# A change to a kernel

A Trainium2 kernel in raw Bass. Each change is traced through the code before it is run; then its result is given, and at the end why.

## The inputs

From the reference program:

~~~python
kernel_name = 'mk_seq_postln_d4_jaxref_r8_6b11e8'
~~~

The reference program's inputs, by name, type and shape:

~~~text
L0_attn_x: float32 [4, 512, 128]
L0_attn_time_decay: float32 [128, 1]
L0_attn_time_first: float32 [128, 1]
L0_attn_time_mix: float32 [1, 1, 128]
L0_attn_Wk: float32 [128, 128]
L0_attn_Wv: float32 [128, 128]
L0_attn_Wr: float32 [128, 128]
L0_attn_Wo: float32 [128, 128]
L0_ffn_W: float32 [8, 128, 128]
L0_ffn_b: float32 [8, 128]
L0_ffn_logits: float32 [8]
L0_ffn_u: float32 [8]
L1_attn_Wq: float32 [8, 8]
L1_attn_Wk: float32 [8, 8]
L1_attn_Wv: float32 [8, 8]
L1_attn_W_out: float32 [128, 128]
L1_attn_b_out: float32 [128]
L1_ffn_gate_w: float32 [8, 128]
L1_ffn_gate_b: float32 [8]
L1_ffn_w1: float32 [8, 128, 176]
L1_ffn_b1: float32 [8, 176]
L1_ffn_w3: float32 [8, 128, 176]
L1_ffn_b3: float32 [8, 176]
L1_ffn_w2: float32 [8, 176, 128]
L1_ffn_b2: float32 [8, 128]
L1_ffn_sw1: float32 [128, 176]
L1_ffn_sb1: float32 [176]
L1_ffn_sw3: float32 [128, 176]
L1_ffn_sb3: float32 [176]
L1_ffn_sw2: float32 [176, 128]
L1_ffn_sb2: float32 [128]
L2_attn_wq: float32 [128, 128]
L2_attn_wk: float32 [128, 128]
L2_attn_wv: float32 [128, 128]
L2_attn_wo: float32 [128, 128]
L2_ffn_ln1_w: float32 [128]
L2_ffn_ln2_w: float32 [128]
L2_ffn_wqkv: float32 [192, 128]
L2_ffn_wo: float32 [128, 128]
L2_ffn_gate_w: float32 [8, 128]
L2_ffn_w13: float32 [8, 512, 128]
L2_ffn_w2: float32 [8, 128, 256]
L3_attn_Wq: float32 [128, 128]
L3_attn_bq: float32 [128]
L3_attn_Wk: float32 [128, 32]
L3_attn_bk: float32 [32]
L3_attn_Wv: float32 [128, 32]
L3_attn_bv: float32 [32]
L3_attn_Wo: float32 [128, 128]
L3_attn_bo: float32 [128]
L3_attn_slopes: float32 [16]
L3_ffn_ln1_g: float32 [128]
L3_ffn_ln1_b: float32 [128]
L3_ffn_w1: float32 [512, 128]
L3_ffn_b1: float32 [512]
L3_ffn_ln2_g: float32 [512]
L3_ffn_ln2_b: float32 [512]
L3_ffn_w2: float32 [128, 512]
L3_ffn_b2: float32 [128]
~~~

## The kernel

This version passes the check below. Parts that the changes do not touch are left out, as marked.

~~~python
from contextlib import ExitStack
import numpy as np
import concourse.bass as bass
from concourse import mybir
F32 = mybir.dt.float32
BF16 = mybir.dt.bfloat16
ALU = mybir.AluOpType
ACT = mybir.ActivationFunctionType
AX_X = mybir.AxisListType.X
AX_XY = mybir.AxisListType.XY
P = 128
NB = 4
T = 512
NT = T // P
H = 16
HD = P // H
GH = 4
NG = H // GH
PARTS = 3
STACK = HD * PARTS * PARTS
# ... lines 21 to 33 left out
NORM_BASE = [sum(NB * len(NORMS[q]) for q in range(p)) for p in range(9)]
LAYERS = [
    dict(phase=L1_ATTN, kv=H, scale=P ** -0.5, causal=False, rope=None, alibi=False),
    dict(phase=L2_ATTN, kv=H, scale=HD ** -0.5, causal=True, rope=0, alibi=False),
    dict(phase=L2_GQA, kv=NG, scale=HD ** -0.5, causal=True, rope=1, alibi=False),
    dict(phase=L3_ATTN, kv=NG, scale=1.0, causal=True, rope=None, alibi=True),
]
PREP_USES = [5 if c["rope"] is not None else 3 for c in LAYERS]
PREP_BASE = [sum(NB * n for n in PREP_USES[:i]) for i in range(4)]
CHAINS = [(0,), (1, 2), (3,)]
_WHOLE = [(t, [j]) for t in range(NT) for j in range(GH)]
_CAUSAL = [(t, [j]) for t in range(2) for j in range(GH)] + [(2, [0, 1]), (2, [2, 3]), (3, [0, 1, 2, 3])]
ST_ITEMS = [_CAUSAL if c["causal"] else _WHOLE for c in LAYERS]
S_ITEMS = [[(NT - 1 - t, js) for t, js in _CAUSAL] if c["causal"] else _WHOLE for c in LAYERS]
NI = [len(x) for x in S_ITEMS]
ITEM_BASE = [sum(NB * NG * n for n in NI[:i]) for i in range(4)]
# ... lines 50 to 55 left out
def kt_end(L, kt):
    return max(i for i, (t, _) in enumerate(ST_ITEMS[L]) if t == kt) + 1
def neighbours(L, b, g):
    chain = next(c for c in CHAINS if L in c)
    at = chain.index(L)
    before = chain[at - 1] if at else None
    after = chain[at + 1] if at + 1 < len(chain) else None
    is_first, is_last = isinstance(b, int) and b == 0, isinstance(b, int) and b == NB - 1
    last_block = None if is_first and before is None else (before, NB - 1) if is_first else (L, b - 1)
    next_block = None if is_last and after is None else (after, 0) if is_last else (L, b + 1)
    prev = (L, b, g - 1) if g else last_block and (*last_block, NG - 1)
    follow = (L, b, g + 1) if g < NG - 1 else next_block and (*next_block, 0)
    ahead = (L, b, g + 2) if g < 2 else next_block and (*next_block, g - 2)
    return prev, follow, ahead, next_block if g == 0 else None, last_block
NORM_BESIDE, LINEAR_SUM_BESIDE, LINEAR_NORM_BESIDE = 1, 6, 8
XT_BESIDE, LINEAR_BESIDE, LINEAR_XT_BESIDE = 3, 4, 11
SHIFT_BESIDE = 7
AFTER = {L1_MOE: 1, L2_MOE: 3}
PE_START = {L1_MOE: {0: 0, 1: 1, 2: 2, 3: 3, 4: 4}, L2_MOE: {0: 0, 1: 1, 2: 2}}
DVE_START = {L1_MOE: {0: 0, 1: 1, 2: 2, 3: 3}, L2_MOE: {3: 2}}
ACT_START = {L1_MOE: {5: ["v"], 6: ["q0"], 7: ["q1"], 8: ["k0"], 9: ["k1"]}, L2_MOE: {1: ["q"], 2: ["k"], 6: ["q1"], 8: ["k1"]}}
PE_PREP = {True: {0: 0, 2: 1, 4: 2, 6: 3, 8: 4}, False: {0: 0, 2: 1, 4: 2}}
DVE_PREP = {True: {0: 0, 2: 1, 4: 2, 6: 3}, False: {5: 2}}
# ... lines 79 to 84 stand in the diff
EARLIER = dict(norm=(2, 1), stats2=(2, 1), norm2=(2, 3), xt=(2, 6), out=(2, 7))
GATED_FIRST = NB - 1
LOGITS_AT, GATES_AT = {2: 0, 4: 1, 9: 2}, 9
GATES_T_AT = {5: 0, 7: 1, 9: 2}
TERNARY_ABS_AT, TERNARY_SUM_AT, TERNARY_AT, SLOPES_AT = (2, 0), (2, 1), (2, 8), (3, 12)
LATE_LOGITS_AT, LATE_GATES_AT, LATE_T_AT = 8, 9, 11
GATED_BY = {0: L1_MOE, 2: L2_MOE}
BEFORE = {L1_MOE: 0, L2_MOE: 2}
MOE_CHUNKS = {L1_MOE: 13, L2_MOE: 16}
MOE_BASE = {L1_MOE: 0, L2_MOE: NB * 13}
W_COLS, _at = {}, 0
for _n, _w in [("l0_k", P), ("l0_v", P), ("l0_r", P), ("l0_o", P), ("l1_out", P),
               ("l2_q", P), ("l2_qs", P), ("l2_k", P), ("l2_ks", P), ("l2_v", P), ("l2_o", P),
               ("g_q", P), ("g_qs", P), ("g_k", 32), ("g_ks", 32), ("g_v", 32), ("g_o", P),
               ("l3_q", P), ("l3_k", 32), ("l3_v", 32), ("l3_o", P), ("l1_gate", E), ("l2_gate", E)]:
    W_COLS[_n] = (_at, _at + _w)
    _at += _w
# ... lines 102 to 136 left out
def at_least(eng, sem, count):
    if isinstance(count, int) and count <= 0:
        return
    eng.wait_ge(sem, count)
def build(nc, d):
    ctx = ExitStack()
    with ctx:
        def sb(name, shape, dt=F32):
            return ctx.enter_context(nc.sbuf_tensor(name, shape, dt))
        def sem(name):
            return ctx.enter_context(nc.semaphore(name))
# ... lines 148 to 158 left out
        identb = sb("identb", [P, P], BF16)
        maskb = sb("maskb", [P, P], BF16)
# ... lines 161 to 174 left out
        QS = sb("QS", [P, H, T], BF16)
        KS = sb("KS", [P, H, T], BF16)
        PQ = sb("PQ", [P, PARTS, T], BF16)
        PK = sb("PK", [P, PARTS, T], BF16)
        QF = sb("QF", [P, T])
        KF = sb("KF", [P, T])
# ... lines 181 to 186 left out
        PT = [sb(f"PT{i}", [P, GH, T]) for i in range(2)]
        M = [sb(f"M{i}", [P, NT * GH]) for i in range(2)]
        MR = sb("MR", [P, NT * GH])
        MS = [sb(f"MS{i}", [P, NT, PARTS, GH], BF16) for i in range(2)]
        MSB = [sb(f"MSB{i}", [PARTS * GH, T], BF16) for i in range(2)]
        OT = sb("OT", [P, T])
        OR = sb("OR", [P, NT * GH])
# ... lines 194 to 217 left out
        GWP = sb("GWP", [P, NB * NT, PARTS, NGATE], BF16)
        rev = sb("rev", [P, E])
        sel0 = sb("sel0", [P, 12, E])
        A1 = [PT[0][:, 0, :], PT[0][:, 1, :]]
        U1 = [PT[0][:, 2, :], PT[0][:, 3, :]]
        S1 = [sb(f"S1{i}", [P, T])[:, :] for i in range(2)]
        H1 = [PT[1][:, i, :] for i in range(NT)] + [sb("H4", [P, T])[:, :]]
        XM0, XM, KM, KE = (PT[0][:, i, :] for i in range(4))
        SG, KV, RWKV = (PT[1][:, i, :] for i in range(3))
        cols0 = sb("cols0", [P, 4])
        HG = PT[0]
        HT2 = PT[1]
# ... lines 230 to 235 left out
        LD_1 = 16 * (4 + 3 * H + 4)
        ld_c, ld_w0 = sem("load_first"), sem("load_l0_weights")
        ld_x, ld_0, ld_w, ld_1, ld_m1, ld_m2, ld_f = (sem("load_" + n) for n in
                                                      ("x", "l0", "weights", "l1", "moe1", "moe2", "ffn"))
        pool_const = sem("pool_const")
        pool_passed, pe_passed = sem("pool_passed"), sem("pe_passed")
        y_ready, y_added, var_ready, rstd_ready, normed, x_saved, xt_ready, xt_evac, out_done = (sem(n) for n in (
            "pe_y", "dve_y_added", "dve_var", "pool_rstd", "dve_normed", "pool_x_saved", "pe_xt", "act_xt", "dma_out"))
        z_sem, z2_sem, sel_ready, xm0_ready, xm_ready, kvr_ready, km_ready, ke_ready, rwkv_ready, y0_done = (sem(n) for n in (
            "act_z", "dve_z", "dve_sel", "pool_xm0", "dve_xm", "pe_kvr", "dve_km", "act_ke", "dve_rwkv", "pe_l0_done"))
        c0a, c0b, sg_ready = sem("act_cols0"), sem("dve_cols0"), sem("act_sigmoid")
        kv_ready = sem("dve_kv")
        (proj_ready, prep_evac, parts_ready, parts_stored, v_placed, s_ready, max_done, m_split, mt_ready, m_evac,
         st_ready, exp_done, pv_done, o_evac, ot_ready, o_normed, ao_ready, ao_evac, xts_ready, alibi_rows) = (sem(n) for n in (
             "pe_proj", "prep_evac", "pool_parts", "dma_parts", "pool_v", "pe_scores", "dve_max", "dve_shift",
             "pe_shift", "act_shift", "pe_scores_t", "act_exp", "pe_pv", "act_o", "pe_o_t", "dve_o", "pe_ao", "act_ao",
             "pool_xts", "dma_alibi"))
# ... lines 253 to 258 stand in the diff
         h_ready, yc_done) = (sem(n) for n in (
             "pe_logits", "dve_gmax", "act_gexp", "dve_gates", "pe_gates_t", "act_gates_t", "pool_rwb", "pe_ab", "act_a", "dve_u",
             "act_silu", "dve_h", "pe_chunk"))
        (qs_ready, qm_ready, fu_ready, fb_ready, fg_ready, fv_ready, fr_ready, fn_ready, ft_ready, ft_evac) = (sem(n) for n in (
            "dve_absum", "pe_absum", "pe_up", "dve_up", "act_gelu", "dve_fvar", "pool_frstd", "dve_fnorm", "pe_ft", "act_ft"))
        scr_q = nc.dram_tensor("scr_q", [H * STACK * T], BF16, kind="Internal").ap().tensor
        scr_k = nc.dram_tensor("scr_k", [H * STACK * T], BF16, kind="Internal").ap().tensor
        def wc(name):
            return WC[:, W_COLS[name][0]:W_COLS[name][1]]
        def cc(name, i=0, rows=P):
            return CC[0:rows, C_COLS[name][0] + i:C_COLS[name][0] + i + 1]
        def rc(name):
            return RC[:, R_COLS[name][0]:R_COLS[name][1]]
        def blk(t, b):
            return t[:, b * T:(b + 1) * T] if isinstance(b, int) else t[:, bass.ds(b * T, T)]
        def tiles(ap, n=NT):
            return ap.rearrange("p (a b) -> p a b", a=n)
        Y = bank[6]
# ... lines 277 to 284 left out
        def prep_uses(L):
            return ["q", "qs", "k", "ks", "v"] if LAYERS[L]["rope"] is not None else ["q", "k", "v"]
        def U(L, b, g):
            return (b + NB * L) * NG + g
        def half(L, b, g):
            return (b + NB * L) * 2 + g // 2
        def item(L, b, g, i=0):
            return (b * NG + g) * NI[L] + (ITEM_BASE[L] + i)
        def sequence(L, unit, Fori):
            for g in range(NG):
                unit(L, 0, g)
            with Fori(1, NB - 1) as b:
                for g in range(NG):
                    unit(L, b, g)
            for g in range(NG):
                unit(L, NB - 1, g)
        def xt_bank(p, b):
            here = p in (L1_ATTN, L2_ATTN, L2_GQA, L3_ATTN) and not (is_last(b) and p != L2_ATTN)
            return bank[6] if here else bank[7]
        def prep_bank(L, b, what):
            if isinstance(b, int) and b == 0 and starts_chain(L):
                return bank[3 + "qkv".index(what)] if L == 0 else bank[7]
            return bank[6]
        def gate_part(p, part):
            return (0 if p == L1_MOE else 2) + part
        def gate_tiles(part):
            return slice(GATED_FIRST * NT, NB * NT) if part else slice(0, GATED_FIRST * NT)
        def starts_chain(L):
            return any(L == c[0] for c in CHAINS)
        def ends_chain(L):
            return any(L == c[-1] for c in CHAINS)
        def q_from(L, t):
            return t * P if LAYERS[L]["causal"] else 0
        def k_to(L, t):
            return (t + 1) * P if LAYERS[L]["causal"] else T
        def kv_slot(L, g, j):
            return g if LAYERS[L]["kv"] == NG else g * GH + j
        @block.sync
        def _(sp):
            xT = d["xT"].rearrange("c (b t) -> c b t", b=NB)
            sp.dma_start(CC[:, :], d["cols"]).then_inc(ld_c, 16)
            sp.dma_start(XTP[:, 0, 1:T + 1], xT[:, 0, :]).then_inc(ld_c, 16)
            sp.dma_start(WC[:, 0:4 * P], d["wpack"][:, 0:4 * P]).then_inc(ld_w0, 16)
            sp.dma_start(RC[:, :], d["rows"].partition_broadcast(P)).then_inc(ld_0, 16)
            sp.dma_start(XTP[:, 1:NB, 1:T + 1], xT[:, 1:NB, :]).then_inc(ld_x, 16)
            sp.dma_start(W0[:, :, :], d["L0_ffn_W"].rearrange("n d e -> d n e")).then_inc(ld_0, 16)
            sp.dma_start(ident[:, :], d["ident"]).then_inc(ld_x, 16)
            sp.dma_start(tiles(X[:, :], NB * NT), d["L0_attn_x"].rearrange("b (t p) c -> p (b t) c", p=P)).then_inc(ld_x, 16)
            sp.dma_start(WC[:, 4 * P:W_TOTAL], d["wpack"][:, 4 * P:W_TOTAL]).then_inc(ld_w, 16)
            sp.dma_start(QS[STACK:P, :, :], d["qpad"]).then_inc(ld_1, 16)
            sp.dma_start(KS[STACK:P, :, :], d["kpad"]).then_inc(ld_1, 16)
            sp.dma_start(identb[:, :], d["identb"]).then_inc(ld_1, 16)
            sp.dma_start(maskb[:, :], d["maskb"]).then_inc(ld_1, 16)
            sp.wait_ge(pool_const, 1)
            for i, n in enumerate(("l1_wq", "l1_wk", "l1_wv")):
                for h in range(H):
                    sp.dma_start(WQKV1[h * HD:(h + 1) * HD, i, h * HD:(h + 1) * HD], d[n]).then_inc(ld_1, 16)
# ... lines 342 to 352 left out
            def store_parts(L, b):
                B = b + NB * L
                nk = LAYERS[L]["kv"] * HD
                for g in range(NG):
                    at_least(sp, stack_landed[g], B * 32)
                at_least(sp, parts_ready, B * 2 + 1)
                for j in range(PARTS):
                    sp.dma_start(bass.AP(tensor=scr_q, offset=j * T, ap=[[9 * T, P], [3 * T, 3], [1, T]]),
                                 PQ[:, :, :]).then_inc(parts_stored, 16)
                at_least(sp, parts_ready, B * 2 + 2)
                for i in range(PARTS):
                    sp.dma_start(bass.AP(tensor=scr_k, offset=3 * i * T, ap=[[9 * T, nk], [T, 3], [1, T]]),
                                 PK[0:nk, :, :]).then_inc(parts_stored, 16)
                at_least(sp, parts_stored, (B + 1) * 96)
            def load_stack(L, b, g):
                if not (L == 0 and isinstance(b, int) and b == 0):
                    if isinstance(b, int) and b == 0:
                        sp.wait_ge(st_ready, item(L - 1, NB - 1, g, NI[L - 1]))
                    else:
                        sp.wait_ge(st_ready, item(L, b - 1, g, NI[L]))
                sp.dma_start(QS[0:STACK, g * GH:(g + 1) * GH, :],
                             bass.AP(tensor=scr_q, offset=g * GH * STACK * T, ap=[[T, STACK], [STACK * T, GH], [1, T]])
                             ).then_inc(stack_landed[g], 16)
                n = GH if LAYERS[L]["kv"] == H else 1
                sp.dma_start(KS[0:STACK, g * n:(g + 1) * n, :],
                             bass.AP(tensor=scr_k, offset=g * n * STACK * T, ap=[[T, STACK], [STACK * T, n], [1, T]])
                             ).then_inc(stack_landed[g], 16)
            def load_shift(L, b, g):
                at_least(sp, m_evac, U(L, b, g) + 1)
                for i in range(PARTS):
                    sp.dma_start(QS[ROWS_SHIFT + i:ROWS_SHIFT + i + 1, g * GH:(g + 1) * GH, :],
                                 MSB[g % 2][i * GH:(i + 1) * GH, :]).then_inc(shift_landed[g % 2], 16)
            def attention_sp(L):
                if LAYERS[L]["alibi"]:
                    sp.wait_ge(slope_ready, 1)
                    sp.wait_ge(st_ready, ITEM_BASE[L])
                    for i in range(PARTS):
                        for k in range(2):
                            r = STACK + 2 * i + k
                            sp.dma_start(QS[r:r + 1, :, :], slope_w[:, i, :]).then_inc(alibi_rows, 16)
                    sp.dma_start(KS[STACK:STACK + ALIBI, 0:NG, :], d["kpos"]).then_inc(alibi_rows, 16)
# ... lines 394 to 398 left out
                def unit(L, b, g):
                    prev, follow, ahead, prep, end = neighbours(L, b, g)
# ... lines 401 to 404 left out
                    if prep:
                        store_parts(*prep)
                        load_stack(*prep, 0)
                    elif g >= 2 and ahead:
                        load_stack(ahead[0], ahead[1], g - 1)
# ... lines 410 to 424 left out
        def _(pool):
            g = nc.gpsimd
            def wait(sem, count):
                at_least(pool, sem, count)
                if not isinstance(count, int):
                    pool.sem_inc(pool_passed, 1)
# ... lines 431 to 434 left out
            g.iota(rev[:, :], pattern=[[-1, E]], base=E, channel_multiplier=0, allow_small_or_imprecise_dtypes=True)
# ... lines 436 to 448 left out
            g.memset(VA[:, :, :, HD:HD + 1], 1.0)
            g.memset(RWT[:, :], 0.0).then_inc(pool_const, 1)
            pool.drain()
            def rstd(idx, eps):
                wait(var_ready, idx + 1)
# ... lines 454 to 456 left out
            def post_root(p, b):
                n0 = norm_index(p, b)
                if p == L2_GQA:
                    wait(var_ready, n0 + 1)
                    g.tensor_copy(blk(X1, b), YB[:, :, :].rearrange("p a b -> p (a b)")).then_inc(x_saved, 1)
                rstd(n0, LN_EPS)
            def post_save(p, b):
                pi = post_index(p, b)
                n0 = norm_index(p, b)
                if p in (L2_GQA, LAST):
                    return
                wait(normed, pi + 1) if len(NORMS[p]) == 1 else wait(var_ready, n0 + 2)
                if p in NEXT_BIAS:
                    if p == L0_MIX:
                        wait(sel_ready, 1)
                    bias = NEXT_BIAS[p]()
                    g.tensor_tensor(tiles(blk(X, b)), N1[:, :, :], bias.rearrange("p (a b) -> p a b", a=1).to_broadcast([P, NT, P]),
                                    ALU.add).then_inc(x_saved, 1)
                else:
                    g.tensor_copy(blk(X, b), N1[:, :, :].rearrange("p a b -> p (a b)")).then_inc(x_saved, 1)
                if len(NORMS[p]) == 2:
                    rstd(n0 + 1, LN_EPS)
            def post(p, b):
                post_root(p, b)
                post_save(p, b)
            def layer0_pool(b):
                if not is_last(b):
                    if is_first(b):
                        pool.wait_ge(ld_x, 48)
                    shifted(b + 1)
                if not is_first(b):
                    post(L0_MIX, b - 1)
# ... lines 489 to 513 stand in the diff
                wait(prep_evac, (b + 1) * PREP_USES[L] + PREP_BASE[L])
                wait(pv_done, (U(L, b, gg) - 3) * NT)
                g.tensor_copy(VA[:, :, gg * n:(gg + 1) * n, 0:HD],
                              VST[:, :, gg * n * HD:(gg + 1) * n * HD].rearrange("p t (h e) -> p t h e", e=HD)
                              ).then_inc(v_placed, 1)
            def shift(L, b, gg):
                m = M[gg % 2][:, :].rearrange("p (t j) -> p t j", j=GH)
                r = MR[:, :].rearrange("p (t j) -> p t j", j=GH)
                to = MS[gg % 2]
                wait(max_done, item(L, b, gg, NI[L]))
                wait(mt_ready, U(L, b, gg) - 1)
                g.tensor_copy(to[:, :, 0, :], m)
                pool.drain()
                g.tensor_tensor(r, m, to[:, :, 0, :], ALU.subtract)
                pool.drain()
                g.tensor_copy(to[:, :, 1, :], r)
                pool.drain()
                g.tensor_tensor(to[:, :, 2, :], r, to[:, :, 1, :], ALU.subtract).then_inc(m_split, 1)
            def start_pool(L):
                if L:
                    prep_pool(L, 0)
                for gg in range(3):
                    place_v(L, 0, gg)
            def attention_pool(L):
                p = LAYERS[L]["phase"]
                if starts_chain(L):
                    shift(L, 0, 0)
# ... lines 541 to 559 stand in the diff
            def moe_pool(p):
                def body(b):
                    if p == L1_MOE:
                        wait(gt_evac, b * 2 + 2)
                        wait(y_ready, b + NB * p)
                        g.tensor_copy(RWB[:, :], blk(RW9, b)).then_inc(rwb_ready, 1)
                    if not is_first(b):
                        post(p, b - 1)
                post(LAYERS[BEFORE[p]]["phase"], NB - 1)
                for_blocks(pool, body)
                start_pool(AFTER[p])
                post(p, NB - 1)
            for_inner_blocks(pool, layer0_pool)
            post(L0_MIX, NB - 1)
            post(L0_LINEAR, NB - 1)
            start_pool(0)
            attention_pool(0)
            moe_pool(L1_MOE)
# ... lines 578 to 581 left out
            def ffn_pool(b):
                wait(fv_ready, b + 1)
# ... lines 584 to 590 left out
        def _(act):
            a = nc.scalar
            def xt_out(p, b):
# ... lines 594 to 598 left out
                elif p == L2_GQA:
                    i = a.activation(dst, src, ACT.Copy, scale=cc("ln2_w"))
                elif p == L3_ATTN:
# ... lines 602 to 617 left out
            def layer0_act(b):
# ... lines 619 to 622 left out
                if not is_first(b):
                    xt_out(L0_MIX, b - 1)
                    if is_last(b):
                        for what in ("q", "k", "v", "q1", "k1"):
                            prep_act(0, 0, what)
                    xt_out(L0_LINEAR, b - 1)
            def prep_act(L, b, what):
                c = LAYERS[L]
                B = b + NB * L
                base = b * PREP_USES[L] + PREP_BASE[L]
                nk = c["kv"] * HD
                rope = c["rope"] is not None
                i = 0 if what[0] == "q" else 1
                f, parts, n = ((QF, PQ, P), (KF, PK, nk))[i]
                if what == "xts" and isinstance(b, int):
                    return
                if what == "xts":
                    act.wait_ge(xt_evac, post_index(c["phase"] - 1, b) + 1)
                    at_least(act, proj_ready, base)
                    a.activation(XTS[:, :], blk(XT, b), ACT.Copy).then_inc(xts_ready, 1)
                elif what == "v":
                    if c["alibi"]:
                        return
                    act.wait_ge(proj_ready, base + PREP_USES[L])
                    at_least(act, v_placed, B * NG)
                    a.activation(VST[:, :, 0:nk], tiles(prep_bank(L, b, "v")[:, :])[:, :, 0:nk], ACT.Copy).then_inc(prep_evac, 1)
                elif what in ("q", "k"):
                    act.wait_ge(proj_ready, base + i + 1)
                    at_least(act, parts_ready, B * 2 - 1 + i)
                    at_least(act, parts_stored, B * 96)
                    if c["alibi"]:
                        k = dict(func=ACT.Identity, scale=HD ** -0.5 if i == 0 else 1.0, bias=bqs[:, :] if i == 0 else cc("bk", rows=n))
                    else:
                        k = dict(func=ACT.Copy)
                    a.activation(parts[0:n, 0, :], prep_bank(L, b, what)[0:n, :], **k).then_inc(cast_done, 1)
                    a.activation(f[0:n, :], prep_bank(L, b, what)[0:n, :], **k).then_inc(prep_evac, 1)
                elif what[1] == "0":
                    act.wait_ge(rotated, b * 2 + (NB * 2 * (L - 1) + i + 1))
                    at_least(act, parts_stored, B * 96)
                    a.activation(parts[0:n, 0, :], f[0:n, :], ACT.Copy).then_inc(cast_done, 1)
                else:
                    act.wait_ge(rest_ready, B * 2 + i + 1)
                    a.activation(parts[0:n, 1, :], RA[0:n, i, :], ACT.Copy).then_inc(cast_done, 1)
            def m_out(L, b, g):
# ... lines 667 to 669 left out
                a.activation(MSB[g % 2][:, :], bank[7][0:PARTS * GH, 0:T // 2].bitcast(BF16), ACT.Copy).then_inc(m_evac, 1)
# ... lines 671 to 673 left out
            def ao_out(L, b):
                B = b + NB * L
                act.wait_ge(ao_ready, B + 1)
                at_least(act, y_ready, b + NB * LAYERS[L]["phase"])
                a.activation(AOT[:, :], bank[6][:, :], ACT.Copy).then_inc(ao_evac, 1)
            def attention_act(L):
                c = LAYERS[L]
                p = c["phase"]
# ... lines 682 to 684 left out
                def unit(L, b, g):
                    u = U(L, b, g)
                    prev, follow, ahead, prep, end = neighbours(L, b, g)
                    for i, (kt, js) in enumerate(ST_ITEMS[L]):
                        q0 = q_from(L, kt)
                        w = T - q0
                        act.wait_ge(st_ready, item(L, b, g, i) + 1)
                        at_least(act, pv_done, u * NT + kt - 1)
                        a.activation(PT[kt % 2][:, js[0]:js[-1] + 1, q0:T],
                                     tiles(bank[st_bank(L, g, i)][:, 0:w * len(js)], len(js)), ACT.Exp,
                                     scale=c["scale"]).then_inc(exp_done, 1)
                        if prep:
                            for what in places[LAYERS[prep[0]]["rope"] is not None].get(i, ()):
                                prep_act(*prep, what)
# ... lines 699 to 704 left out
                        if end and (g, i) == end_at(L, b)["out"]:
                            xt_out(LAYERS[end[0]]["phase"], end[1])
# ... lines 707 to 709 left out
                if ends_chain(L):
                    o_out(L, U(L, NB - 1, NG - 1), NG - 1)
# ... lines 712 to 715 left out
            def moe_act(p):
                L = BEFORE[p]
                n = MOE_CHUNKS[p]
                def body(b):
                    k0 = b * n + MOE_BASE[p]
                    for c in range(n):
# ... lines 722 to 730 left out
                        if is_first(b):
                            if c == 0:
                                ao_out(L, NB - 1)
                            if c == XT_OUT_AT:
                                xt_out(LAYERS[L]["phase"], NB - 1)
                            if c == LATE_GATES_AT:
                                gate_exp(p, 1)
                        elif c == XT_OUT_AT:
                            xt_out(p, b - 1)
                        if is_last(b):
                            for what in ACT_START[p].get(c, ()):
                                prep_act(AFTER[p], 0, what)
# ... lines 743 to 778 left out
        def _(dve):
# ... lines 780 to 846 left out
            def pick():
# ... lines 848 to 855 left out
                v.scalar_tensor_tensor(sel0[:, 7, :], sel0[:, 6, :], sel0[:, 4, 3:4], rev[:, :], ALU.is_ge, ALU.mult)
# ... lines 857 to 872 left out
            def layer0_dve(b):
# ... lines 874 to 884 left out
                for i, src in enumerate((KV, KE)):
# ... lines 886 to 913 left out
            def prep_dve(L, b, i):
                c = LAYERS[L]
                B = b + NB * L
                base = b * PREP_USES[L] + PREP_BASE[L]
                what = prep_uses(L)[i]
                nk = c["kv"] * HD
                if what == "v":
                    if c["alibi"]:
                        dve.wait_ge(proj_ready, base + i + 1)
                        at_least(dve, v_placed, B * NG)
                        v.tensor_tensor(VST[:, :, 0:nk], tiles(prep_bank(L, b, "v")[:, :])[:, :, 0:nk],
                                        rc("bv").rearrange("p (a b) -> p a b", a=1).to_broadcast([P, NT, nk]), ALU.add).then_inc(prep_evac, 1)
                elif c["rope"] is not None:
                    n, k = (P, 0) if what[0] == "q" else (nk, 1)
                    sw = len(what) == 2
                    dve.wait_ge(proj_ready, base + i + 1)
                    at_least(dve, parts_ready, B * 2 - 1 + k)
                    v.tensor_tensor((RB if sw else RA)[0:n, k, :], prep_bank(L, b, what)[0:n, :], tables[0:n, c["rope"], int(sw), :],
                                    ALU.mult).then_inc(prep_evac, 1)
            def reduce(L, b, g, i):
                t, js = S_ITEMS[L][i]
                kl = k_to(L, t)
                dve.wait_ge(s_ready, item(L, b, g, i) + 1)
                if i == 0:
                    at_least(dve, m_split, U(L, b, g) - 1)
                v.tensor_reduce(M[g % 2][:, t * GH + js[0]:t * GH + js[-1] + 1], tiles(bank[S_ORDER[L][i]][:, 0:kl * len(js)], len(js)),
                                AX_X, ALU.max, negate=True).then_inc(max_done, 1)
            def o_norm(L, b, g, u):
                dve.wait_ge(ot_ready, u + 1)
                o = bank[7][:, :].rearrange("p (t j e) -> p t j e", t=NT, j=GH)
                r = OR[:, :].rearrange("p (t j e) -> p t j e", t=NT, j=GH)
                v.reciprocal(r, o[:, :, :, HD:HD + 1])
                dve.drain()
                v.tensor_tensor(AO[:, :, g * 32:(g + 1) * 32].rearrange("p t (j e) -> p t j e", j=GH), o[:, :, :, 0:HD],
                                r.to_broadcast([P, NT, GH, HD]), ALU.mult).then_inc(o_normed, 1)
            def attention_dve(L):
                c = LAYERS[L]
                p = c["phase"]
# ... lines 952 to 964 left out
                def unit(L, b, g):
                    u = U(L, b, g)
                    prev, follow, ahead, prep, end = neighbours(L, b, g)
                    for i in range(NI[L]):
                        if ahead and i < NI[ahead[0]]:
                            reduce(*ahead, i)
                        if prep:
                            at = DVE_PREP[LAYERS[prep[0]]["rope"] is not None]
                            if i in at:
                                prep_dve(*prep, at[i])
                        if prev and i == O_NORM_AT:
                            o_norm(*prev, u - 1)
                        if end and (g, i) == Y_SUM_AT:
                            post_sum(LAYERS[end[0]]["phase"], end[1])
                        if end and (g, i) == Y_STATS_AT:
                            post_stats(LAYERS[end[0]]["phase"], end[1])
                        if end and (g, i) == end_at(L, b)["norm"]:
                            post_norm(LAYERS[end[0]]["phase"], end[1])
                        if end and (g, i) == end_at(L, b)["stats2"]:
                            post_stats2(LAYERS[end[0]]["phase"], end[1])
                        if end and (g, i) == end_at(L, b)["norm2"]:
                            post_norm2(LAYERS[end[0]]["phase"], end[1])
# ... lines 987 to 999 left out
                if ends_chain(L):
                    o_norm(L, NB - 1, NG - 1, U(L, NB - 1, NG - 1))
            def top(src, onehot, tmp, mx):
# ... lines 1003 to 1006 left out
                v.tensor_tensor(tmp, src, bc(mx), ALU.is_ge)
# ... lines 1008 to 1014 left out
            def gates(p, part):
# ... lines 1016 to 1019 left out
                parts = GWP[:, t, :, :]
# ... lines 1021 to 1054 left out
                v.tensor_copy(parts[:, :, 0, :], gw)
                dve.drain()
                v.tensor_tensor(gwr, gw, parts[:, :, 0, :], ALU.subtract)
                dve.drain()
                v.tensor_copy(parts[:, :, 1, :], gwr)
                dve.drain()
                v.tensor_tensor(parts[:, :, 2, :], gwr, parts[:, :, 1, :], ALU.subtract).then_inc(gw_ready, 1)
            def gates_out(p, b, src, parts=False):
                gi = 0 if p == L1_MOE else 1
                dve.wait_ge(gt_ready, (gi * NB + b) * 2 + (2 if parts else 1))
                if parts:
# ... lines 1066 to 1068 left out
            def moe_dve(p):
                n = MOE_CHUNKS[p]
                before = LAYERS[BEFORE[p]]["phase"]
# ... lines 1072 to 1109 left out
            def ternary():
# ... lines 1111 to 1118 left out
                for i, w in enumerate((FW1[:, :], w2)):
# ... lines 1120 to 1131 left out
            def slopes():
                dve.wait_ge(ld_f, 48)
                v.tensor_scalar(bqs[:, :], cc("bq"), HD ** -0.5, None, ALU.mult)
# ... lines 1135 to 1182 left out
        def _(pe):
            mm = nc.tensor.matmul
# ... lines 1185 to 1195 left out
            def y_out(lhs, w, b, p):
                for i in range(NT):
                    r = mm(Y[:, i * P:(i + 1) * P], lhs[:, i * P:(i + 1) * P], w, start=True, stop=True)
# ... lines 1199 to 1201 left out
            def kvr(b):
# ... lines 1203 to 1205 left out
                for i, n in enumerate(("l0_k", "l0_v", "l0_r")):
                    r = mm(bank[i][:, :], wc(n), XM, start=True, stop=True)
# ... lines 1208 to 1229 left out
            def prep_pe(L, b, i):
                c = LAYERS[L]
                B = b + NB * L
                base = b * PREP_USES[L] + PREP_BASE[L]
                what = prep_uses(L)[i]
                if prep_bank(L, b, what) in bank[6:]:
                    at_least(pe, prep_evac, base + i)
                if i == 0:
                    if prep_bank(L, b, what) is bank[7]:
                        pe.wait_ge(xt_evac, NB * c["phase"] - 2)
                    elif prep_bank(L, b, what) is bank[6]:
                        pe.wait_ge(xt_evac, b + NB * c["phase"] - 2)
                    else:
                        pe.wait_ge(xt_evac, post_index(L0_LINEAR, 0) + 1)
                w = attn_weights(L)[("q", "qs", "k", "ks", "v").index(what)]
                n = w.shape[1]
                if what == "v":
# ... lines 1247 to 1249 left out
                    for t in range(NT):
                        r = mm(prep_bank(L, b, what)[:, t * P:t * P + n], x[:, t * P:(t + 1) * P], w, start=True, stop=True)
                else:
                    if not isinstance(b, int) and n < P:
                        pe.sem_inc(pe_passed, 1)
                    r = mm(prep_bank(L, b, what)[0:n, :], w, blk(XT, b), start=True, stop=True)
                r.then_inc(proj_ready, 1)
            def score(L, b, g, i):
                t, js = S_ITEMS[L][i]
                causal = LAYERS[L]["causal"]
                kl = k_to(L, t)
                if i == 0:
                    pe.wait_ge(stack_landed[g], (b + NB * L + 1) * 32)
                    if LAYERS[L]["alibi"]:
                        pe.wait_ge(alibi_rows, 7 * 16)
                at_least(pe, max_done, item(L, b, g, i) + 1 - s_back(L, i))
                for n, j in enumerate(js):
                    s = bank[S_ORDER[L][i]][:, n * kl:(n + 1) * kl]
                    r = mm(s, QS[0:ROWS_SHIFT, g * GH + j, t * P:(t + 1) * P], KS[0:ROWS_SHIFT, kv_slot(L, g, j), 0:kl],
                           start=True, stop=not causal)
                    if causal:
                        r = mm(s[:, kl - P:kl], identb[:, :], maskb[:, :], start=False, stop=True)
# ... lines 1272 to 1287 stand in the diff
                q0 = q_from(L, kt)
# ... lines 1289 to 1295 stand in the diff
                r.then_inc(pv_done, 1)
            def shift_t(L, b, g):
                w = U(L, b, g)
                pe.wait_ge(m_split, w + 1)
                pe.wait_ge(o_normed, w - 1) if not isinstance(w, int) or w > 1 else None
                to = bank[7][0:PARTS * GH, 0:T // 2].bitcast(BF16)
                for t in range(NT):
                    r = tr(to[:, t * P:(t + 1) * P], MS[g % 2][:, t, :, :].rearrange("p a b -> p (a b)"), identb[:, :])
                r.then_inc(mt_ready, 1)
            def o_t(L, u, shifts, last=False):
                pe.wait_ge(o_evac, u + 1)
                pe.wait_ge(m_evac, shifts)
                if last:
                    pe.wait_ge(o_normed, u + 1)
                for t in range(NT):
                    r = tr(bank[7][:, t * P:(t + 1) * P], OT[:, t * P:(t + 1) * P], ident[:, :])
                r.then_inc(ot_ready, 1)
            def ao_t(L, b, preps):
                pe.wait_ge(o_normed, U(L, b, NG - 1) + 2)
# ... lines 1315 to 1318 left out
            def attention_pe(L):
                c = LAYERS[L]
                p = c["phase"]
# ... lines 1322 to 1339 left out
                def unit(L, b, g):
                    u = U(L, b, g)
                    prev, follow, ahead, prep, end = neighbours(L, b, g)
                    for i in range(NI[L]):
                        score_t(L, b, g, i)
                        if ahead:
                            score(*ahead, i)
                        if prep:
                            at = PE_PREP[LAYERS[prep[0]]["rope"] is not None]
                            if i in at:
                                prep_pe(*prep, at[i])
                        if prev and i == 1:
                            values(*prev, NT - 1)
                        for kt in range(NT - 1):
                            if i == min(kt_end(L, kt) + 1, NI[L] - 1):
                                values(L, b, g, kt)
# ... lines 1356 to 1359 left out
                        if end and g == 0 and i == AO_T_AT:
                            ao_t(*end, PREP_BASE[prep[0]] + (prep[1] + 1) * PREP_USES[prep[0]] if prep else PREP_BASE[L] + NB * PREP_USES[L])
                        if end and (g, i) == Y_AT:
                            pe.wait_ge(ao_evac, end[1] + NB * end[0] + 1)
                            y_out(AOT, attn_weights(end[0])[5], end[1], LAYERS[end[0]]["phase"])
                        if end and (g, i) == end_at(L, b)["xt"]:
                            xt(LAYERS[end[0]]["phase"], end[1], bank[6])
                        if L == 3 and is_last(b) and (g, i) == TERNARY_SUM_AT:
                            pe.wait_ge(qs_ready, 1)
                            pe.wait_ge(max_done, ITEM_BASE[L] + NB * NG * NI[L])
                            mm(bank[5][:, 0:2], ones[:, :], qa[:, 0, 0:2], start=True, stop=True).then_inc(qm_ready, 1)
# ... lines 1371 to 1377 left out
                if ends_chain(L):
                    values(L, NB - 1, NG - 1, NT - 1)
                    o_t(L, U(L, NB - 1, NG - 1), U(L, NB - 1, NG - 1) + 1, True)
            def last_ao(L):
                ao_t(L, NB - 1, NB * PREP_USES[L] + PREP_BASE[L])
            def last_y(L):
                pe.wait_ge(ao_evac, NB * L + NB)
                y_out(AOT, attn_weights(L)[5], NB - 1, LAYERS[L]["phase"])
            def scored(L):
                pe.wait_ge(exp_done, ITEM_BASE[L] + NB * NG * NI[L])
                pe.wait_ge(max_done, ITEM_BASE[L] + NB * NG * NI[L])
            def logits(p, b, to):
                pe.wait_ge(xt_evac, NB * (p - 1) + b + 1)
                first = 0 if b < GATED_FIRST else b
                if b == 0:
                    pe.wait_ge(max_done, ITEM_BASE[BEFORE[p]] + NB * NG * NI[BEFORE[p]])
                for i in range(b * NT, (b + 1) * NT):
                    at = (i - first * NT) * E
                    r = mm(to[:, at:at + E], XT[:, i * P:(i + 1) * P], wc("l1_gate" if p == L1_MOE else "l2_gate"), start=True, stop=True)
                if b >= GATED_FIRST - 1:
                    r.then_inc(lg_ready, 1)
            def gates_t(p, b, to, parts=False):
                gi = 0 if p == L1_MOE else 1
                pe.wait_ge(gw_ready, gate_part(p, b // GATED_FIRST) + 1)
                at_least(pe, gt_evac, (gi * NB + b) * 2 + (1 if parts else 0))
                for i in range(NT):
                    if parts:
                        r = tr(to[0:PARTS * NGATE, 0:T // 2].bitcast(BF16)[:, i * P:(i + 1) * P],
                               GWP[:, b * NT + i, :, :].rearrange("p a b -> p (a b)"), identb[:, :])
# ... lines 1407 to 1409 left out
            def moe_pe(p):
# ... lines 1411 to 1417 left out
                def up(b, c):
# ... lines 1419 to 1421 left out
                    mm(bank[c % 2][:, :], MW1[:, c * P:(c + 1) * P], blk(XT, b), start=True, stop=True)
                    mm(bank[2 + c % 2][:, :], MW3[:, c * P:(c + 1) * P], blk(XT, b), start=True, stop=True)
                    if c == 0 and is_last(b):
                        pe.wait_ge(gt_evac, (gi * NB + NB) * 2)
                    mm(bank[4 + c % 2][:, :], SEL[:, c, :], blk(RWT, b), start=True, stop=True).then_inc(ab_ready, 1)
                def down(b, c):
# ... lines 1428 to 1431 left out
                    for i in range(NT):
                        r = mm(Y[:, i * P:(i + 1) * P], H1[c % NH1[p]][:, i * P:(i + 1) * P], MW2[:, c, :], start=(c == 0 and i == 0),
                               stop=(p == L2_MOE and c == n - 1), skip_group_check=True)
                    r.then_inc(yc_done, 1)
                    if c == n - 1 and p == L1_MOE:
                        pe.wait_ge(rwb_ready, b + 1)
                        for i in range(NT):
                            r = mm(Y[:, i * P:(i + 1) * P], RWB[:, i * P:(i + 1) * P], MB2[:, :], start=False, stop=True, skip_group_check=True)
                        r.then_inc(y_ready, 1)
                    elif c == n - 1:
                        pe.drain().then_inc(y_ready, 1)
                def body(b):
                    first = isinstance(b, int) and b == 0
                    for c in range(n):
# ... lines 1446 to 1450 left out
                        elif c < SUM_AT:
                            pass
                        elif c == SUM_AT + 1:
                            down(b, 0)
                            down(b, 1)
                        elif c > SUM_AT + 1:
                            down(b, c - 2)
                        if first:
# ... lines 1459 to 1462 left out
                            if c == XT_AT:
                                xt(LAYERS[L]["phase"], NB - 1, bank[7])
# ... lines 1465 to 1468 left out
                        elif c == XT_AT:
# ... lines 1470 to 1495 left out
            def ffn_down(b):
                at_least(pe, y_added, b + NB * LAST)
                for c in range(4):
                    pe.wait_ge(ft_evac, b * 4 + c + 1)
                    for i in range(NT):
                        r = mm(Y[:, i * P:(i + 1) * P], HT2[:, c, i * P:(i + 1) * P], FW2[:, c, :], start=(c == 0 and i == 0), stop=(c == 3),
                               skip_group_check=True)
                r.then_inc(y_ready, 1)
            def ffn_pe(b):
# ... lines 1505 to 1511 left out
                for i in range(NT):
                    at_least(pe, fb_ready, b * NT + i + 1 - NT)
                    mm(bank[i][:, :], XTS[:, i * P:(i + 1) * P], FW1[:, :], start=True, stop=True).then_inc(fu_ready, 1)
# ... lines 1515 to 1523 left out
def _rotary(interleaved):
    freqs = np.float32(1.0) / np.float32(10000.0) ** (np.arange(0, HD, 2, dtype=np.float32) / np.float32(HD))
    angle = np.arange(T, dtype=np.float32)[None, :] * freqs[:, None].astype(np.float32)
    ch = np.arange(P) % HD
    f = ch // 2 if interleaved else ch % (HD // 2)
    sign = np.where((ch % 2 == 0) if interleaved else (ch < HD // 2), -1.0, 1.0).astype(np.float32)
    return np.stack([np.cos(angle)[f], np.sin(angle)[f] * sign[:, None]]).astype(np.float32)
def _swap(n, interleaved):
    ch = np.arange(n)
    return ch ^ 1 if interleaved else ch ^ (HD // 2)
def kernel(**inputs):
# ... lines 1535 to 1572 left out
    arrays["identb"] = np.eye(P).astype(bf)
    arrays["maskb"] = np.where(np.arange(P)[None, :] > np.arange(P)[:, None], MASKED, 0.0).astype(bf)
# ... lines 1575 to 1594 left out
    for i, (f, n) in enumerate(((f1, 9 * f1), (f2, E * f2))):
# ... lines 1596 to 1608 left out
    arrays["kpos"] = c(np.broadcast_to(np.tile(kp, (PARTS, 1))[:, None, :], (ALIBI, NG, T)))
# ... lines 1610 to 1615 left out
~~~

## The check

Each version is built for the chip and then run in the instruction-level simulator with its race detector on. The run must end, and the outputs must be finite and agree with the reference within bounds. A version can fail by a data race, a semaphore race, a deadlock, NaN or inf, wrong values, a read of memory that it has not written, or a refusal by the build. The simulator fills memory that was never written with NaN and refuses most reads of bytes that still belong to an earlier tile.

## Change 1, to the kernel above

~~~diff
--- before.py
+++ after.py
@@ -79,6 +79,8 @@
 ACT_PREP = {True: {0: ["xts"], 4: ["q0"], 6: ["q1"], 8: ["v", "k0"], 9: ["k1"]},
             False: {0: ["xts"], 1: ["q"], 3: ["k"], 4: ["q1"], 5: ["v"], 6: ["k1"]}}
 CASTS = {True: ["q0", "q1", "k0", "k1"], False: ["q", "k", "q1", "k1"]}
+POOL_PREP = {True: {1: ["q sum", "q rest"], 2: ["k sum", "q last", "k rest"], 4: ["k last"]},
+             False: {0: ["q rest"], 1: ["k rest", "q last"], 2: ["k last"]}}
 SHIFT_T_AT, O_OUT_AT, O_T_AT, O_NORM_AT, AO_T_AT, AO_OUT_AT = 3, 2, 6, 7, 9, 10
 Y_AT, Y_SUM_AT, Y_STATS_AT = (1, 1), (1, 3), (1, 5)
 LATER = dict(norm=(2, 2), stats2=(2, 4), norm2=(3, 2), xt=(3, 5), out=(3, 6))
@@ -253,6 +255,7 @@
         qm_used, tern_ready = sem("dve_absum_used"), sem("dve_ternary")
         slope_ready = sem("dve_slope")
         rotated, rest_ready, cast_done = sem("pool_rotated"), sem("pool_rest"), sem("act_cast")
+        masked = sem("pool_masked")
         stack_landed = [sem(f"dma_stack{g}") for g in range(NG)]
         shift_landed = [sem(f"dma_shift{i}") for i in range(2)]
         (lg_ready, gm_ready, ge_ready, gw_ready, gt_ready, gt_evac, rwb_ready, ab_ready, a_evac, u_ready, s1_ready,
@@ -489,25 +492,38 @@
                     if is_last(b):
                         prep_pool(0, 0)
                     post(L0_LINEAR, b - 1)
-            def prep_pool(L, b):
+            def prep_step(L, b, what):
                 B = b + NB * L
                 c = LAYERS[L]
                 rope = c["rope"] is not None
                 base = b * PREP_USES[L] + PREP_BASE[L]
-                nk = c["kv"] * HD
-                for i, (f, parts, n) in enumerate(((QF, PQ, P), (KF, PK, nk))):
-                    x = "qk"[i]
+                x, step = what.split()
+                i = "qk".index(x)
+                f, parts, n = ((QF, PQ, P), (KF, PK, c["kv"] * HD))[i]
+                if step == "sum":
                     if rope:
                         wait(prep_evac, base + 2 * i + 2)
                         g.tensor_tensor(f[0:n, :], RA[0:n, i, :], RB[0:n, i, :], ALU.add).then_inc(rotated, 1)
                         pool.drain()
-                    else:
+                elif step == "rest":
+                    if not rope:
                         wait(prep_evac, base + i + 1)
                     wait(cast_done, B * 4 + 1 + CASTS[rope].index(x + "0" if rope else x))
                     g.tensor_tensor(RA[0:n, i, :], f[0:n, :], parts[0:n, 0, :], ALU.subtract).then_inc(rest_ready, 1)
+                else:
                     wait(cast_done, B * 4 + 1 + CASTS[rope].index(x + "1"))
                     pool.drain()
                     g.tensor_tensor(parts[0:n, 2, :], RA[0:n, i, :], parts[0:n, 1, :], ALU.subtract).then_inc(parts_ready, 1)
+            def prep_pool(L, b):
+                for what in ("q sum", "q rest", "q last", "k sum", "k rest", "k last"):
+                    prep_step(L, b, what)
+            def mask(L, b, gg, kt):
+                if not LAYERS[L]["causal"]:
+                    return
+                wait(exp_done, item(L, b, gg, kt_end(L, kt)))
+                diagonal = PT[kt % 2][:, :, kt * P:(kt + 1) * P]
+                g.affine_select(diagonal, diagonal, pattern=[[0, GH], [1, P]], compare_op=ALU.is_ge, fill=0.0, base=0,
+                                channel_multiplier=-1).then_inc(masked, 1)
             def place_v(L, b, gg):
                 c = LAYERS[L]
                 n = GH if c["kv"] == H else 1
@@ -541,19 +557,24 @@
                     shift(L, 0, 1)
                 def unit(L, b, gg):
                     prev, follow, ahead, prep, end = neighbours(L, b, gg)
+                    steps = POOL_PREP[LAYERS[prep[0]]["rope"] is not None] if prep else {}
                     if gg == 0:
                         place_v(L, b, 3)
-                    if prep:
-                        prep_pool(*prep)
-                    if gg == 1 and end:
-                        post_root(LAYERS[end[0]]["phase"], end[1])
-                    if gg == 2 and end:
-                        post_save(LAYERS[end[0]]["phase"], end[1])
-                    if gg == 2 and ahead:
-                        place_v(ahead[0], ahead[1], 0)
-                        place_v(ahead[0], ahead[1], 1)
-                    if gg == 3 and ahead:
-                        place_v(ahead[0], ahead[1], 2)
+                    for kt in range(NT):
+                        for what in steps.get(kt, ()):
+                            prep_step(*prep, what)
+                        mask(L, b, gg, kt)
+                        if gg == 1 and end and kt == 1:
+                            post_root(LAYERS[end[0]]["phase"], end[1])
+                        if gg == 2 and end and kt == 0:
+                            post_save(LAYERS[end[0]]["phase"], end[1])
+                        if gg == 2 and ahead and kt == 1:
+                            place_v(ahead[0], ahead[1], 0)
+                            place_v(ahead[0], ahead[1], 1)
+                        if gg == 3 and ahead and kt == 1:
+                            place_v(ahead[0], ahead[1], 2)
+                    for what in steps.get(NT, ()):
+                        prep_step(*prep, what)
                     if ahead:
                         shift(*ahead)
                 sequence(L, unit, pool.Fori)
@@ -1272,16 +1293,13 @@
                 r.then_inc(s_ready, 1)
             def score_t(L, b, g, i):
                 kt, js = ST_ITEMS[L][i]
-                causal = LAYERS[L]["causal"]
                 w = T - q_from(L, kt)
                 if i == 0:
                     pe.wait_ge(shift_landed[g % 2], (half(L, b, g) + 1) * 48)
                 at_least(pe, exp_done, item(L, b, g, i) - 1)
                 for n, j in enumerate(js):
                     s = bank[st_bank(L, g, i)][:, n * w:(n + 1) * w]
-                    r = mm(s, KS[:, kv_slot(L, g, j), kt * P:(kt + 1) * P], QS[:, g * GH + j, T - w:T], start=True, stop=not causal)
-                    if causal:
-                        r = mm(s[:, 0:P], maskb[:, :], identb[:, :], start=False, stop=True)
+                    r = mm(s, KS[:, kv_slot(L, g, j), kt * P:(kt + 1) * P], QS[:, g * GH + j, T - w:T], start=True, stop=True)
                 r.then_inc(st_ready, 1)
             def values(L, b, g, kt):
                 u = U(L, b, g)
@@ -1289,7 +1307,10 @@
                 if kt == 0:
                     at_least(pe, o_evac, u)
                     pe.wait_ge(v_placed, u + 1)
-                pe.wait_ge(exp_done, item(L, b, g, kt_end(L, kt)))
+                if LAYERS[L]["causal"]:
+                    pe.wait_ge(masked, (u - NB * NG) * NT + kt + 1)
+                else:
+                    pe.wait_ge(exp_done, item(L, b, g, kt_end(L, kt)))
                 for j in range(GH):
                     r = mm(bank[4][32 * j:32 * (j + 1), q0:T], VA[:, kt, kv_slot(L, g, j), :], PT[kt % 2][:, j, q0:T],
                            start=(kt == 0), stop=(kt == NT - 1))
~~~

### Trace

**Step 1. Hunks.**
- Hunk 1 adds `POOL_PREP`, a table of prep steps keyed by key tile.
- Hunk 2 adds the semaphore `masked`.
- Hunk 3 splits `prep_pool` into `prep_step` ("sum", "rest", "last") over QF/KF, PQ/PK, RA, RB. It adds `mask`, an in-place GpSimd `affine_select` on the diagonal 128 columns of `PT[kt % 2]`.
- Hunk 4 rewrites the pool `unit`: prep steps, four masks, `post_root`, `post_save` and `place_v` are spread over kt.
- Hunk 5 drops the `maskb` matmul from `score_t`, so each st bank region gets one matmul with `stop=True`.
- Hunk 6 makes `values` wait on `masked` in causal layers instead of `exp_done`.

**Step 2. Is the select geometry right?** The scores in `score_t` put KS on the stationary side, so partition = key and free = query. `PT[kt % 2][:, :, kt*P:(kt+1)*P]` is [128, 4, 128]. The kept condition is 0·j + q − partition ≥ 0, thus q ≥ k, with 0.0 elsewhere. That matches `maskb` (masked where key > query). Columns q0 = kt·128 onward were written by exp; for kt = 3 these are 384..511. Nothing unwritten is read. PT is fp32 SBUF, which GpSimd may access, and no operand is in PSUM.

**Step 3. Counts of `masked`.** The causal layers are 1, 2, 3. Layer 0 returns before any increment. For L=1, b=0, g=0, u=16: the wait is (16−16)·4+kt+1 = 1..4. Middle, L=1, b=2, g=1: u=25, waits 37..40; nine earlier units gave 36. Last, L=3, b=3, g=3: u=63, waits 189..192, and 48 units × 4 = 192. Exact.

**Step 4. Are the PT accesses ordered?** Exp of a tile to mask: `kt_end` is 4, 8, 10, 11, and `wait(exp_done, item(L, b, gg, kt_end(L, kt)))` covers every head. Mask to PE read: the increment rides on the select itself, and the Trainium skill's GPSIMD reference says completion of a Pool instruction means its writes have landed on all eight cores. PE read to next exp: `at_least(act, pv_done, u * NT + kt - 1)`; exp of kt=2 needs u·4+1, meaning `values` kt=0, itself behind mask 0. So the mask is ordered before the overwrite by the chain masked → pv_done → exp. The wait on `exp_done` that `values` lost is implied by the mask's own wait.

**Step 5. Does a rope prep unit (g=0) deadlock?** PE runs `values` kt=0 at i=5, kt=1 at i=9, kt=2 at i=10, kt=3 in the next unit at i=1.
- Pool starts with `place_v(L,b,3)`: pv_done ≥ (U(L,b,3)−3)·4 = u·4, given by PE at i=1 after previous mask 3. That mask was issued in the previous pool unit.
- Mask 0 needs exp items 0..3; PE reaches i=3 without this unit's masks.
- "q sum" needs prep_evac base+2 (DVE i=2). "q rest" needs cast q0, ACT i=4 after `rotated`, which the sum raised. PE is free through i=5 with mask 0.
- Mask 1 needs exp item 7. ACT at i=6 waits `rest_ready` for q1, already raised before mask 1.
- "k sum" needs base+4 (i=6); "q last" needs q1 (i=6); "k rest" needs k0, ACT i=8. ACT first does "v", needing PE prep 4 at i=8; PE needs mask 1 only at i=9. Exp item 8 needs pv_done u·4+1, given at i=5.
- Mask 2 needs exp item 9; PE issues `score_t` 9 before `values` kt=1. ACT k1 at i=9 needs the k rest, issued before mask 2.
- Mask 3 needs item 10, whose exp needs `values` kt=1. PE then waits on mask 2 only. "k last" follows. No cycle.

**Step 6. Layer 3 prep.** "q rest" sits before mask 0: cast q at ACT i=1. "k rest" and "q last" sit before mask 1: casts at ACT i=3 and i=4; PE has mask 0 for i=5. "k last": k1 at i=6, while PE stops only at i=9. Closed. For layer 0 the same table runs without masks.

**Step 7. `post_root`, `post_save`, `place_v`.** `post_root` after mask 1 of g=1 waits on variance from DVE (1,5), which hangs on PE (1,1). `post_save` follows mask 0 of g=2. With the early table, `norm2` at (2,3) on DVE needs the second rstd, hence mask 0, hence exp item 3; PE issues `score_t` 3 and needs no DVE (2,3) for it. With the late table, stats2 at (2,4) precedes PE's stop at i=9. `place_v` slots 0,1,2 wait for at most pv_done u·4, given at i=1. The bodies of `post_norm` and `end_at` are left out.

**Step 8. Does the shift starve?** `shift(*ahead)` comes after mask 3 of the unit. `shift_t` in the next unit at i=3 wants it; the pool can finish the previous unit without that step. DVE's `m_split` wait, U−1, refers to an older shift.

**Step 9. Prep order changes.** The q last now comes after the k sum or k rest. `rotated`, `rest_ready` and `parts_ready` still count q then k; cast waits B·4+1..4 keep the `CASTS` order. The RA halves are separate by i. A drain follows each sum and precedes each last, so same-engine reads across Pool instructions keep their drain. Next-block writers of RA, QF and KF wait on `parts_ready` of their own half.

**Step 10. PSUM.** Each region gets a single `start=True, stop=True` matmul, as in layer 0; nothing accumulates afterwards, so cleared bits harm nothing.

**Step 11. Can exp overflow without the additive mask?** The subtracted maximum covers causal keys only, so future keys in the diagonal tile may have positive exponents. In layers 1 and 2 only ordinary score differences count. In layer 3 the position term grows by slope times up to 127. If the steepest slope were about 0.707, that is 89.8, above the fp32 exp limit near 88.7, and an inf could stand briefly in PT. The slopes and `kpos` construction are left out. The select replaces rather than multiplies, so such an element becomes 0.0 before `values` reads it; an inf would not reach an output. Whether it arises, and is objected to in passing, the printed lines do not show.

**Step 12. Weighing.** Ordering, counts and geometry hold. The riskiest new access is the in-place select on PT between exp and the value matmul; `pe.wait_ge(masked, (u - NB * NG) * NT + kt + 1)` closes it. The remaining doubt is a transient inf in layer 3. The forecast is a pass.

Verdict before the run: it passes the check (chance of passing: 72 in 100).

### Result

The version produced NaN or inf.

~~~text
NonfiniteError: dt.float32@bank2_set:[[512, 128], [1, 512]]_acted has 5709 nonfinite elements, 8.71124267578125%
~~~

## Trying a fix

Step 11 found this fault: `bank2_set` with suffix `_acted` names the Exp output, and its 5709 nonfinite elements are objected to before the select. The message names no layer. Restoring `maskb` would duplicate the select; clamping positive exponents at zero before Exp spares causal keys.

~~~diff
--- before.py
+++ after.py
@@ -712,7 +712,12 @@
                         act.wait_ge(st_ready, item(L, b, g, i) + 1)
                         at_least(act, pv_done, u * NT + kt - 1)
-                        a.activation(PT[kt % 2][:, js[0]:js[-1] + 1, q0:T],
-                                     tiles(bank[st_bank(L, g, i)][:, 0:w * len(js)], len(js)), ACT.Exp,
-                                     scale=c["scale"]).then_inc(exp_done, 1)
+                        probs = PT[kt % 2][:, js[0]:js[-1] + 1, q0:T]
+                        scores = tiles(bank[st_bank(L, g, i)][:, 0:w * len(js)], len(js))
+                        if c["causal"]:
+                            a.activation(probs, scores, ACT.Relu, scale=-c["scale"])
+                            act.drain()
+                            a.activation(probs, probs, ACT.Exp, scale=-1.0).then_inc(exp_done, 1)
+                        else:
+                            a.activation(probs, scores, ACT.Exp, scale=c["scale"]).then_inc(exp_done, 1)
                         if prep:
                             for what in places[LAYERS[prep[0]]["rope"] is not None].get(i, ()):
~~~

Relu of the negated scaled score is never negative, so Exp stays within 0 to 1. Causal scores already lie at or below zero, up to rounding. The drain orders the in-place read, and `exp_done` still rises once per item after both accesses, so counts and bank reuse hold. The risks are the drain on the activation engine and a second fault in the left-out lines; a pass is more likely than not. Chance of passing: 77 in 100.

The patched version passed the check.

The run confirms that clamping before Exp removes the nonfinite values and that the drain is accepted; it does not identify the layer, and the patched version was not run on a chip. That `bank2_set` is a bank of scores was read from its name, since `st_bank` is left out; the pass supports that reading, because the patch alters only the causal Exp. The overflow is cured and the late select kept. Given up: a second activation and a drain per item in layers 1 to 3, also on columns past the diagonal block, where no clamp is needed.

## Why change 1 failed

A subtracted maximum bounds only the keys it was taken over. `reduce` reads `kl = k_to(L, t)` columns whose diagonal block `score` still masks. Before the change, `maskb` in `score_t` masked future keys ahead of exp. Layer 3's `alibi=True` likely makes it the source.

On a chip, likely only the checker objects (not run): infs fall only inside the diagonal block, and `values` waits on `masked`.

The trace in hindsight. Step 11 reached the right place and then set it aside: "an inf would not reach an output". The check's list of failures names "NaN or inf" without limiting it to outputs, so reaching an output was not the test.

It also worked from a supposed steepest slope of about 0.707. For equal content scores that gives overflow only at key distances 126 and 127, which is 2 + 1 = 3 elements per head in a diagonal block. The message reports 5709, so the slope or the content differences were larger than that estimate supposes.

Step 12 then called this a remaining doubt, named the in-place select the riskiest new access, and still forecast a pass. The counts and waits in steps 3 to 6 hold on recount. The patched version leaves them as they were.

To carry over. When a mask moves from before exp to after it, check whether the subtracted maximum covers the keys no longer masked, or something else bounds their exponents, especially with a position bias. Where the check rejects inf on the way, a later overwrite with 0.0 does not help.
